# First version of a five-engine GNN layer with residual and layer norm: split float32r matmuls over 5 user groups, hand-placed semaphores

A Trainium2 kernel in raw Bass, reviewed for correctness before it was run.

## The reference

~~~python
import numpy as np
import jax
import jax.numpy as jnp
def _softmax(x, axis=-1):
    return jax.nn.softmax(x, axis=axis)
def _gelu(x):
    return jax.nn.gelu(x, approximate=True)
def _silu(x):
    return jax.nn.silu(x)
def _sigmoid(x):
    return jax.nn.sigmoid(x)
def _layernorm(x, axis=-1, eps=1e-05):
    m = jnp.mean(x, axis=axis, keepdims=True)
    v = jnp.var(x, axis=axis, keepdims=True)
    return (x - m) / jnp.sqrt(v + eps)
def _scatter_add(tgt, idx, src, axis=0):
    return tgt.at[idx].add(src)
def _segment_sum(src, seg, n):
    return jax.ops.segment_sum(src, seg, n)
kernel_name = 'mk_adj_resnorm_d1_adj_r2_6542ea'
def setup_inputs(seed: int=0):
    np.random.seed(seed)
    _w = jnp.asarray
    def _rec_inputs():
        import jax
        import jax.numpy as jnp
        _gk = jax.random.key(seed)
        x = -8.776e-05 + 1 * jax.random.normal(jax.random.fold_in(_gk, 1), (10000, 128), jnp.float32)
        _a = jax.random.bernoulli(jax.random.fold_in(_gk, 2), 0.0002, (10000, 10000))
        _a = jnp.logical_or(_a, jnp.eye(10000, dtype=bool))
        _af = _a.astype(jnp.float32)
        _af = _af * jax.random.uniform(jax.random.fold_in(_gk, 3), (10000, 10000), jnp.float32, 0.05, 1)
        adj = _af
        return (x, adj)
    x, adj = _rec_inputs()
    def _L0_gnn_setup():
        import jax, jax.numpy as jnp
        import numpy as np
        N_USER = 10000
        N_ITEM = 10000
        HID = 128
        key = jax.random.key(seed)
        k1, k2, k3, k4, k5, k6, k7 = jax.random.split(key, 7)
        scale = 1.0 / np.sqrt(HID)
        return {'user_feat': jax.random.normal(k1, (N_USER, HID), dtype=jnp.float32), 'item_feat': jax.random.normal(k2, (N_ITEM, HID), dtype=jnp.float32), 'adj': jax.random.uniform(k3, (N_USER, N_ITEM), dtype=jnp.float32), 'W_item': jax.random.uniform(k4, (HID, HID), dtype=jnp.float32, minval=-scale, maxval=scale), 'b_item': jax.random.uniform(k5, (HID,), dtype=jnp.float32, minval=-scale, maxval=scale), 'W_user': jax.random.uniform(k6, (HID, HID), dtype=jnp.float32, minval=-scale, maxval=scale), 'b_user': jax.random.uniform(k7, (HID,), dtype=jnp.float32, minval=-scale, maxval=scale)}
    _L0_gnn_all = _L0_gnn_setup()
    _L0_gnn_in = {k: v for k, v in _L0_gnn_all.items() if k in ('item_feat', 'W_item', 'b_item', 'W_user', 'b_user')}
    del _L0_gnn_all
    return {'x': x, 'adj': adj, 'L0_gnn_item_feat': _L0_gnn_in['item_feat'], 'L0_gnn_W_item': _L0_gnn_in['W_item'], 'L0_gnn_b_item': _L0_gnn_in['b_item'], 'L0_gnn_W_user': _L0_gnn_in['W_user'], 'L0_gnn_b_user': _L0_gnn_in['b_user']}
def reference(x, adj, L0_gnn_item_feat, L0_gnn_W_item, L0_gnn_b_item, L0_gnn_W_user, L0_gnn_b_user):
    import jax
    import jax.numpy as jnp
    def _L0_gnn_ref(user_feat, item_feat, adj, W_item, b_item, W_user, b_user):
        import jax, jax.numpy as jnp
        import numpy as np
        N_USER = 10000
        N_ITEM = 10000
        HID = 128
        h = item_feat @ W_item.T + b_item
        b = user_feat @ W_user.T + b_user
        return jax.nn.relu(adj @ h + b)
    x = _layernorm(x + _L0_gnn_ref(x, L0_gnn_item_feat, adj, L0_gnn_W_item, L0_gnn_b_item, L0_gnn_W_user, L0_gnn_b_user), axis=-1)
    return x
_drawn_inputs = setup_inputs
def setup_inputs(seed=0):
    import zlib
    import numpy as np
    out = dict(_drawn_inputs(seed))
    spreads = {}
    factors = {}
    for name, (base, spread) in spreads.items():
        noise = np.random.default_rng([zlib.crc32(name.encode()), seed]).standard_normal(out[name].shape)
        drawn = base * np.exp(spread * noise) if base else spread * noise
        out[name] = jnp.asarray(drawn.astype(out[name].dtype))
    for name, factor in factors.items():
        out[name] = (out[name] * factor).astype(out[name].dtype)
    return out
~~~

## The kernel

A first version; none has passed the check yet.

The kernel computes layernorm(x + relu(adj @ h + x @ W_user.T + b_user)), with h = item_feat @ W_item.T + b_item, keeping channels on partitions and users on the free axis. Every adjacency tile and every h tile is split into a rounded float32r part and its remainder, so three fast matmuls per tile give near-fp32 accuracy. Users run in five groups of 2000 that fill four PSUM banks. Computing h is woven into the first group, and each group's relu, transpose, statistics and store are woven into the next group's stream.

~~~python
from contextlib import ExitStack
import numpy as np
import concourse.bass as bass
from concourse import mybir
from concourse.alu_op_type import AluOpType as ALU
F32 = mybir.dt.float32
F32R = mybir.dt.float32r
ACT = mybir.ActivationFunctionType
USERS, ITEMS, HID, P = 10000, 10000, 128, 128
EPS = 1e-5
GROUPS = 5
GROUP_USERS = USERS // GROUPS
BANK = 512
BANKS = -(-GROUP_USERS // BANK)
WIDTH = [min(BANK, GROUP_USERS - n * BANK) for n in range(BANKS)]
FULL_TILES = ITEMS // P
TAIL = ITEMS - FULL_TILES * P
TAIL_ROWS = 3 * TAIL
LO_ROW = 2 * TAIL
H_TILES = FULL_TILES + 1
GROUP_ROWS = FULL_TILES * P + TAIL_ROWS
TAIL_STEP, X_STEP = FULL_TILES, FULL_TILES + 1
STEPS = FULL_TILES + 2
COUNTED = STEPS - 1
SLOTS = 4
BLOCKS = STEPS // SLOTS
GROUP_START = 0
FIRST_GROUP = 0
assert STEPS % SLOTS == 0 and TAIL_STEP // SLOTS == BLOCKS - 1
BATCH = BANK // HID
H_BATCHES = -(-H_TILES // BATCH)
CHUNK = 4 * BATCH
CHUNKS = -(-H_TILES // CHUNK)
SUBS = -(-GROUP_USERS // P)
SUB_USERS = [min(P, GROUP_USERS - s * P) for s in range(SUBS)]
SUBS_PER_BANK = BANK // P
STATS_BLOCKS = (2, 3)
MERGE_BLOCK, VAR_BLOCK, RSTD_BLOCK, SHIFT_BLOCK = 4, 5, 6, 7
NORM_BLOCKS = (8, 9)
STORE_BLOCK = 11
WOVEN = 10
def build(nc, adj_T, x_T, item_T, w_item_T, w_user_T, b_item, b_user, out):
    ctx = ExitStack()
    with ctx:
        def sb(name, shape, dtype=F32):
            return ctx.enter_context(nc.sbuf_tensor(name, shape, dtype))
        def sem(name):
            return ctx.enter_context(nc.semaphore(name))
        raw = sb("raw", [P, SLOTS, GROUP_USERS])
        hi = sb("hi", [P, SLOTS, GROUP_USERS], F32R)
        lo = sb("lo", [P, SLOTS, GROUP_USERS], F32R)
        h_hi = sb("h_hi", [P, H_TILES + 1, HID], F32R)
        h_lo = sb("h_lo", [P, H_TILES + 1, HID], F32R)
        h_tail = sb("h_tail", [TAIL_ROWS, HID], F32R)
        h_sum = sb("h_sum", [P, BATCH * HID])
        res = sb("res", [P, GROUP_USERS])
        stage = sb("stage", [P, 2, CHUNK * P])
        relu = stage[:, 0, 0:GROUP_USERS]
        norm = stage[:, 1, 0:SUBS * HID].rearrange("p (s c) -> p s c", c=HID)
        w_item = sb("w_item", [P, HID])
        w_user = sb("w_user", [P, HID])
        b_item_all = sb("b_item_all", [P, HID])
        b_user_col = sb("b_user_col", [HID, 1])
        ident = sb("ident", [P, P])
        stats = sb("stats", [P, SUBS, 6])
        moments = sb("moments", [P, SUBS, 2])
        std = sb("std", [P, SUBS])
        rstd = sb("rstd", [P, SUBS])
        shift = sb("shift", [P, SUBS])
        acc = ctx.enter_context(nc.psum_tensor("acc", [P, BANKS, BANK], F32))
        aux = ctx.enter_context(nc.psum_tensor("aux", [P, BANKS, BANK], F32))
        weights_loaded = sem("weights_loaded")
        biases_loaded = sem("biases_loaded")
        item_loaded = [sem(f"item_loaded{i}") for i in range(2)]
        raw_loaded = [sem(f"raw_loaded{j}") for j in range(SLOTS)]
        ident_ready = sem("ident_ready")
        moments_ready = sem("moments_ready")
        h_psum_done = sem("h_psum_done")
        h_sum_ready = sem("h_sum_ready")
        h_hi_ready = sem("h_hi_ready")
        h_lo_ready = sem("h_lo_ready")
        w_hi_ready = sem("w_hi_ready")
        w_lo_ready = sem("w_lo_ready")
        tail_stacked = sem("tail_stacked")
        hi_ready = sem("hi_ready")
        lo_ready = sem("lo_ready")
        step_done = sem("step_done")
        acc_done = sem("acc_done")
        relu_done = sem("relu_done")
        y_ready = sem("y_ready")
        transposed = sem("transposed")
        stats_taken = sem("stats_taken")
        merged = sem("merged")
        var_ready = sem("var_ready")
        std_ready = sem("std_ready")
        rstd_ready = sem("rstd_ready")
        shift_ready = sem("shift_ready")
        normed = sem("normed")
        out_stored = sem("out_stored")
        block = ctx.enter_context(nc.Block())
        def banks():
            return [(n, slice(n * BANK, n * BANK + WIDTH[n])) for n in range(BANKS)]
        @block.sync
        def _(sp):
            def load_items(c):
                lo_tile, hi_tile = c * CHUNK, min((c + 1) * CHUNK, H_TILES)
                sp.dma_start(stage[:, c % 2, 0:(hi_tile - lo_tile) * P],
                             item_T[:, lo_tile * P:hi_tile * P]).then_inc(item_loaded[c % 2], 16)
            def load_step(g, b, j, rows=P, first=False):
                if not first:
                    sp.wait_ge(lo_ready, g * STEPS + b * SLOTS + (j - SLOTS + 1))
                row = g * GROUP_ROWS + b * (SLOTS * P) + j * P
                sp.dma_start(raw[0:rows, j, :], adj_T[bass.ds(row, rows), :]).then_inc(raw_loaded[j], 16)
            def load_block(g, b, first=False):
                for j in range(SLOTS):
                    load_step(g, b, j, first=first)
            def load_last_block(g):
                b = BLOCKS - 1
                for j in range(SLOTS - 2):
                    load_step(g, b, j)
                load_step(g, b, SLOTS - 2, rows=TAIL_ROWS)
                sp.wait_ge(lo_ready, g * STEPS + (X_STEP - SLOTS + 1))
                sp.dma_start(raw[:, SLOTS - 1, :], x_T[bass.ds(g * P, P), :]).then_inc(raw_loaded[SLOTS - 1], 16)
            def store(e):
                sp.wait_ge(normed, e + 1)
                whole = SUBS - 1
                rows = out[bass.ds(e * GROUP_USERS, whole * P), :].rearrange("(s p) c -> p s c", p=P)
                sp.dma_start(rows, norm[:, 0:whole, :]).then_inc(out_stored, 16)
                sp.dma_start(out[bass.ds(e * GROUP_USERS + whole * P, SUB_USERS[whole]), :],
                             norm[0:SUB_USERS[whole], whole, :]).then_inc(out_stored, 16)
            load_items(0)
            load_block(0, 0, first=True)
            load_items(1)
            for c in range(2, CHUNKS):
                start = 1 if c == 2 else 4 * (c - 2)
                with sp.Fori(start, 4 * (c - 1)) as b:
                    load_block(0, b)
                sp.wait_ge(h_psum_done, 4 * (c - 1))
                load_items(c)
            with sp.Fori(4 * (CHUNKS - 2), BLOCKS - 1) as b:
                load_block(0, b)
            load_last_block(0)
            with sp.Fori(1, GROUPS) as g:
                with sp.Fori(0, STORE_BLOCK) as b:
                    load_block(g, b)
                store(g - 1)
                with sp.Fori(STORE_BLOCK, BLOCKS - 1) as b:
                    load_block(g, b)
                load_last_block(g)
            store(GROUPS - 1)
            sp.wait_ge(out_stored, 32 * GROUPS)
        @block.gpsimd
        def _(pool):
            pool.dma_start(b_item_all[:, :], b_item.partition_broadcast(P)).then_inc(biases_loaded, 16)
            pool.dma_start(b_user_col[:, :], b_user).then_inc(biases_loaded, 16)
            pool.memset(ident[:, :], 0.0).then_inc(ident_ready, 1)
            pool.wait_ge(ident_ready, 1)
            pool.affine_select(out=ident[:, :], in_=ident[:, :], compare_op=ALU.not_equal, fill=1.0,
                               base=0, pattern=[[-1, P]], channel_multiplier=1).then_inc(ident_ready, 1)
            pool.wait_ge(h_lo_ready, H_BATCHES)
            for row, part in ((0, h_hi), (TAIL, h_lo), (2 * TAIL, h_hi)):
                pool.dma_start(h_tail[row:row + TAIL, :], part[0:TAIL, FULL_TILES, :]).then_inc(tail_stacked, 16)
        @block.scalar
        def _(act):
            def round_step(g, b, j, rows=P, first=False):
                act.wait_ge(raw_loaded[j], g * (16 * BLOCKS) + b * 16 + 16)
                if b is not GROUP_START:
                    act.wait_ge(step_done, g * COUNTED + b * SLOTS + (j - SLOTS + 1))
                elif not first and j < SLOTS - 1:
                    act.wait_ge(step_done, g * COUNTED + (j - SLOTS + 2))
                act.activation(hi[0:rows, j, :], raw[0:rows, j, :], ACT.Copy).then_inc(hi_ready, 1)
            def round_block(g, b, first=False):
                for j in range(SLOTS):
                    round_step(g, b, j, first=first)
            def round_last_block(g):
                b = BLOCKS - 1
                for j in range(SLOTS - 2):
                    round_step(g, b, j)
                round_step(g, b, SLOTS - 2, rows=TAIL_ROWS)
                act.wait_ge(raw_loaded[SLOTS - 1], g * (16 * BLOCKS) + 16 * BLOCKS)
                act.wait_ge(step_done, g * COUNTED + (X_STEP - SLOTS + 1))
                act.activation(res[:, :], raw[:, SLOTS - 1, :], ACT.Copy)
                round_step(g, b, SLOTS - 1)
            def round_h(q, tiles=BATCH):
                act.wait_ge(h_sum_ready, q + 1)
                act.activation(h_hi[:, bass.ds(q * BATCH, tiles), :].rearrange("p t c -> p (t c)"),
                               h_sum[:, 0:tiles * HID], ACT.Copy).then_inc(h_hi_ready, 1)
            def relus(e):
                for n, cols in banks():
                    act.wait_ge(acc_done, e * BANKS + n + 1)
                    act.activation(relu[:, cols], acc[:, n, 0:WIDTH[n]], ACT.Relu,
                                   bias=b_user_col[:, 0:1]).then_inc(relu_done, 1)
            def take_root(e):
                act.wait_ge(var_ready, e + 1)
                act.activation(std[:, :], rstd[:, :], ACT.Sqrt).then_inc(std_ready, 1)
            def normalise(e, subs):
                if subs[0] == 0:
                    act.wait_ge(shift_ready, e + 1)
                    act.wait_ge(out_stored, 32 * e)
                for s in subs:
                    n, users = s // SUBS_PER_BANK, SUB_USERS[s]
                    col = (s % SUBS_PER_BANK) * P
                    done = act.activation(norm[0:users, s, :], aux[0:users, n, col:col + HID], ACT.Identity,
                                          bias=shift[0:users, s:s + 1], scale=rstd[0:users, s:s + 1])
                if s == SUBS - 1:
                    done.then_inc(normed, 1)
            act.dma_start(w_item[:, :], w_item_T).then_inc(weights_loaded, 16)
            act.dma_start(w_user[:, :], w_user_T).then_inc(weights_loaded, 16)
            act.preload_act_table(ACT.Sqrt)
            act.wait_ge(weights_loaded, 32)
            act.wait_ge(biases_loaded, 32)
            act.activation(h_hi[:, H_TILES, :], w_user[:, :], ACT.Copy).then_inc(w_hi_ready, 1)
            def round_block_and_h(b, first=False, tiles=BATCH):
                for j in range(SLOTS):
                    if j == SLOTS // 2:
                        round_h(b + 1, tiles)
                    round_step(0, b, j, first=first)
            round_h(0)
            round_block_and_h(0, first=True)
            with act.Fori(1, BLOCKS - 2) as b:
                round_block_and_h(b)
            round_block_and_h(BLOCKS - 2, tiles=H_TILES - (H_BATCHES - 1) * BATCH)
            round_last_block(0)
            with act.Fori(1, GROUPS) as g:
                e = g - 1
                for b in range(WOVEN):
                    for j in range(SLOTS):
                        if b == 0 and j == SLOTS - 1:
                            relus(e)
                        if b == VAR_BLOCK and j == SLOTS // 2:
                            take_root(e)
                        if b in NORM_BLOCKS and j == 0:
                            half = NORM_BLOCKS.index(b)
                            normalise(e, range(half * SUBS // 2, (half + 1) * SUBS // 2))
                        round_step(g, b, j)
                with act.Fori(WOVEN, BLOCKS - 1) as b:
                    round_block(g, b)
                round_last_block(g)
            relus(GROUPS - 1)
            take_root(GROUPS - 1)
            normalise(GROUPS - 1, range(SUBS))
        @block.vector
        def _(dve):
            def subtract_step(g, b, j):
                dve.wait_ge(hi_ready, g * STEPS + b * SLOTS + (j + 1))
                dve.tensor_tensor(lo[:, j, :], raw[:, j, :], hi[:, j, :].bitcast(F32),
                                  ALU.subtract).then_inc(lo_ready, 1)
            def subtract_block(g, b):
                for j in range(SLOTS):
                    subtract_step(g, b, j)
            def subtract_last_block(g):
                b = BLOCKS - 1
                for j in range(SLOTS - 2):
                    subtract_step(g, b, j)
                dve.wait_ge(hi_ready, g * STEPS + (TAIL_STEP + 1))
                third = slice(LO_ROW, LO_ROW + TAIL)
                dve.tensor_tensor(hi[third, SLOTS - 2, :], raw[third, SLOTS - 2, :],
                                  hi[third, SLOTS - 2, :].bitcast(F32), ALU.subtract).then_inc(lo_ready, 1)
                subtract_step(g, b, SLOTS - 1)
            def add_bias(q, bank, tiles=BATCH):
                dve.wait_ge(h_psum_done, q + 1)
                dve.tensor_tensor(h_sum[:, 0:tiles * HID].rearrange("p (t c) -> p t c", c=HID),
                                  aux[:, bank, 0:tiles * HID].rearrange("p (t c) -> p t c", c=HID),
                                  b_item_all[:, :].unsqueeze(1).to_broadcast([P, tiles, HID]),
                                  ALU.add).then_inc(h_sum_ready, 1)
            def subtract_h(q, tiles=BATCH):
                dve.wait_ge(h_hi_ready, q + 1)
                part = (slice(None), bass.ds(q * BATCH, tiles), slice(None))
                dve.tensor_tensor(h_lo[part].rearrange("p t c -> p (t c)"), h_sum[:, 0:tiles * HID],
                                  h_hi[part].rearrange("p t c -> p (t c)").bitcast(F32),
                                  ALU.subtract).then_inc(h_lo_ready, 1)
            def add_residual(e):
                for n, cols in banks():
                    dve.wait_ge(relu_done, e * BANKS + n + 1)
                    dve.tensor_tensor(res[:, cols], relu[:, cols], res[:, cols], ALU.add).then_inc(y_ready, 1)
            def take_stats(e, bank_list):
                for n in bank_list:
                    dve.wait_ge(transposed, e * BANKS + n + 1)
                    for s in range(n * SUBS_PER_BANK, (n + 1) * SUBS_PER_BANK):
                        users, col = SUB_USERS[s], (s % SUBS_PER_BANK) * P
                        done = dve.bn_stats(stats[0:users, s, :], aux[0:users, n, col:col + HID])
                    done.then_inc(stats_taken, 1)
            def await_stats(e):
                dve.wait_ge(stats_taken, (e + 1) * BANKS)
            def merge_stats(e):
                for s in range(SUBS):
                    done = dve.bn_aggr(moments[0:SUB_USERS[s], s, :], stats[0:SUB_USERS[s], s, :])
                done.then_inc(merged, 1)
            def guard_variance(e):
                dve.wait_ge(merged, e + 1)
                dve.tensor_scalar(rstd[:, :], moments[:, :, 1], EPS, None, ALU.add).then_inc(var_ready, 1)
            def invert_std(e):
                dve.wait_ge(std_ready, e + 1)
                dve.reciprocal(rstd[:, :], std[:, :]).then_inc(rstd_ready, 1)
            def make_shift(e):
                dve.wait_ge(rstd_ready, e + 1)
                dve.scalar_tensor_tensor(out=shift[:, :], in0=moments[:, :, 0], scalar=-1.0, in1=rstd[:, :],
                                         op0=ALU.mult, op1=ALU.mult).then_inc(shift_ready, 1)
            dve.memset(moments[:, :, :], 1.0).then_inc(moments_ready, 1)
            dve.wait_ge(moments_ready, 1)
            dve.wait_ge(w_hi_ready, 1)
            dve.wait_ge(biases_loaded, 32)
            dve.tensor_tensor(h_lo[:, H_TILES, :], w_user[:, :], h_hi[:, H_TILES, :].bitcast(F32),
                              ALU.subtract).then_inc(w_lo_ready, 1)
            def subtract_block_and_h(b, bank, tiles=BATCH):
                for j in range(SLOTS):
                    if j == 0:
                        add_bias(b + 1, bank, tiles)
                    if j == SLOTS // 2:
                        subtract_h(b + 1, tiles)
                    subtract_step(0, b, j)
            add_bias(0, 0)
            subtract_h(0)
            with dve.Fori(0, BLOCKS - 2, 2) as b:
                subtract_block_and_h(b, 1)
                subtract_block_and_h(b + 1, 0)
            subtract_block_and_h(BLOCKS - 2, 1, tiles=H_TILES - (H_BATCHES - 1) * BATCH)
            subtract_last_block(0)
            with dve.Fori(1, GROUPS) as g:
                e = g - 1
                for b in range(WOVEN):
                    if b in STATS_BLOCKS:
                        half = STATS_BLOCKS.index(b)
                        take_stats(e, range(half * BANKS // 2, (half + 1) * BANKS // 2))
                    if b == MERGE_BLOCK:
                        await_stats(e)
                    if b == VAR_BLOCK:
                        guard_variance(e)
                    if b == RSTD_BLOCK:
                        invert_std(e)
                    if b == SHIFT_BLOCK:
                        make_shift(e)
                    for j in range(SLOTS):
                        if b == 0 and j == SLOTS - 1:
                            add_residual(e)
                        subtract_step(g, b, j)
                        if b == MERGE_BLOCK and j == 0:
                            merge_stats(e)
                with dve.Fori(WOVEN, BLOCKS - 1) as b:
                    subtract_block(g, b)
                subtract_last_block(g)
            e = GROUPS - 1
            add_residual(e)
            take_stats(e, range(BANKS))
            await_stats(e)
            merge_stats(e)
            guard_variance(e)
            invert_std(e)
            make_shift(e)
        @block.tensor
        def _(pe):
            def multiply_h(q):
                chunk = q * BATCH // CHUNK
                if q * BATCH % CHUNK == 0:
                    pe.wait_ge(item_loaded[chunk % 2], 16 * (chunk // 2 + 1))
                if q >= 2:
                    pe.wait_ge(h_sum_ready, q - 1)
                for t in range(q * BATCH, min((q + 1) * BATCH, H_TILES)):
                    at = (t - chunk * CHUNK) * P
                    done = pe.matmul(aux[:, q % 2, (t % BATCH) * HID:(t % BATCH + 1) * HID],
                                     stage[:, chunk % 2, at:at + P], w_item[:, :], start=True, stop=True)
                done.then_inc(h_psum_done, 1)
            def multiply(n, j, weights, moving, start=False, stop=False, rows=P):
                return pe.matmul(acc[:, n, 0:WIDTH[n]], weights, moving[0:rows, j, n * BANK:n * BANK + WIDTH[n]],
                                 start=start, stop=stop)
            def multiply_step(g, k):
                j = k % SLOTS
                count = g * STEPS + (k + 1)
                w_hi, w_lo = h_hi[:, k, :], h_lo[:, k, :]
                if 0 < k < FULL_TILES:
                    pe.wait_ge(hi_ready, count)
                    for n in range(BANKS):
                        multiply(n, j, w_hi, hi)
                    for n in range(BANKS):
                        multiply(n, j, w_lo, hi)
                    pe.wait_ge(lo_ready, count)
                    for n in range(BANKS):
                        done = multiply(n, j, w_hi, lo)
                elif k == TAIL_STEP:
                    pe.wait_ge(lo_ready, count)
                    for n in range(BANKS):
                        done = multiply(n, j, h_tail[:, :], hi, rows=TAIL_ROWS)
                else:
                    pe.wait_ge(lo_ready, count)
                    for n in range(BANKS):
                        if k == 0 and g is not FIRST_GROUP:
                            pe.wait_ge(relu_done, g * BANKS + (n - BANKS + 1))
                        multiply(n, j, w_hi, hi, start=(k == 0))
                        multiply(n, j, w_lo, hi)
                        done = multiply(n, j, w_hi, lo, stop=(k == X_STEP))
                        if k == X_STEP:
                            done.then_inc(acc_done, 1)
                if k != X_STEP:
                    done.then_inc(step_done, 1)
            def transpose_banks(e):
                for n in range(BANKS):
                    pe.wait_ge(y_ready, e * BANKS + n + 1)
                    for s in range(n * SUBS_PER_BANK, (n + 1) * SUBS_PER_BANK):
                        users, col = SUB_USERS[s], (s % SUBS_PER_BANK) * P
                        done = pe.transpose(aux[0:users, n, col:col + HID], res[:, s * P:s * P + users], ident[:, :])
                    done.then_inc(transposed, 1)
            pe.wait_ge(weights_loaded, 32)
            pe.wait_ge(ident_ready, 2)
            multiply_h(0)
            multiply_h(1)
            for k in range(STEPS):
                if k % SLOTS == 0:
                    if k // SLOTS + 2 < H_BATCHES:
                        multiply_h(k // SLOTS + 2)
                    pe.wait_ge(h_lo_ready, min(k // SLOTS + 1, H_BATCHES))
                if k == TAIL_STEP:
                    pe.wait_ge(tail_stacked, 48)
                if k == X_STEP:
                    pe.wait_ge(w_lo_ready, 1)
                multiply_step(FIRST_GROUP, k)
            with pe.Fori(1, GROUPS) as g:
                for k in range(STEPS):
                    if k == SLOTS:
                        if_first = g - 1
                        transpose_banks(if_first)
                    multiply_step(g, k)
            transpose_banks(GROUPS - 1)
def kernel(x, adj, L0_gnn_item_feat, L0_gnn_W_item, L0_gnn_b_item, L0_gnn_W_user, L0_gnn_b_user):
    import concourse.bacc as bacc
    from concourse.bass_utils import run_bass_kernel_spmd
    def by_group(a_T):
        rows = a_T.shape[0]
        return np.ascontiguousarray(a_T.reshape(rows, GROUPS, GROUP_USERS).transpose(1, 0, 2)).reshape(
            GROUPS * rows, GROUP_USERS)
    adj_T = np.asarray(adj).T
    tail = adj_T[FULL_TILES * P:]
    item_T = np.zeros((HID, H_TILES * P), np.asarray(L0_gnn_item_feat).dtype)
    item_T[:, :ITEMS] = np.asarray(L0_gnn_item_feat).T
    arrays = {
        "adj_T": by_group(np.concatenate([adj_T, tail, tail])),
        "x_T": by_group(np.ascontiguousarray(np.asarray(x).T)),
        "item_T": item_T,
        "w_item_T": np.ascontiguousarray(np.asarray(L0_gnn_W_item).T),
        "w_user_T": np.ascontiguousarray(np.asarray(L0_gnn_W_user).T),
        "b_item": np.asarray(L0_gnn_b_item),
        "b_user": np.asarray(L0_gnn_b_user).reshape(HID, 1),
    }
    nc = bacc.Bacc("TRN2", target_bir_lowering=False, num_devices=1)
    ins = [nc.dram_tensor(name, a.shape, mybir.dt.from_np(a.dtype), kind="ExternalInput").ap()
           for name, a in arrays.items()]
    out = nc.dram_tensor("out", (USERS, HID), F32, kind="ExternalOutput").ap()
    build(nc, *ins, out)
    result = run_bass_kernel_spmd(nc, [arrays], core_ids=[0])
    return result.results[0]["out"]
~~~

## The check

The check is the build for the chip, then a run in the instruction-level simulator with its race detector on. The run must end, and the outputs must be finite and agree with the reference within bounds. The ways it can end:

A. it passes
B. a data race: two accesses to the same memory (SBUF, PSUM or DRAM) that nothing orders, a PSUM bank conflict among them
C. a semaphore race: a wait that different increments can meet, or an increment or clear that is not ordered with a wait and can change what the wait sees
D. deadlock or hang: instructions wait on each other for ever, whether the build finds the cycle, the simulator stops, or the run times out
E. NaN or inf turns up in an output or on the way
F. wrong values: finite, but they differ from the reference by more than the check allows
G. a read of memory that was never written or still holds another tile's data, or an access out of bounds
H. the build refuses the kernel: no space, an operand or instruction that the hardware rules do not allow, or a check of the builder such as low-precision accumulation
I. the chip stops the program with an error

## The review, before the run

**Slots `raw`, `hi`, `lo` (4 each, 80 steps per group).**
- `hi_ready` and `lo_ready` rise by 80 per group: 78 full tiles, the tail and x. `step_done` rises by 79, because X_STEP is not counted.
- SP reloads `raw` after `lo_ready >= g*80 + b*4 + j - 3`, which is exactly step k-4. At g=1, b=0, j=0 that is 77, step 76, the last user of slot 0.
- ACT rewrites `hi` after `step_done` for step k-4. At a group start, j=0..2 wait for `g*79 + j - 2`, which covers steps 76, 77 and 78.
- Slot 3 last held X_STEP and has no count. `relus(e)` stands before that `round_step` and waits for all four `acc_done` values, so the slot is covered.
- `lo` is guarded indirectly: DVE waits for `hi_ready`, which ACT raises only after PE left the slot. `raw_loaded[j]` has one DMA in flight and gains 320 per group, matching the wait.

**Tail.** `h_tail` holds hi, lo, hi in 16-row thirds. The moving rows are hi, hi, lo after DVE rewrites partitions 32..47 in place. PE waits for `lo_ready` and `tail_stacked >= 48`. Rows 48..127 are never read.

**h pipeline.**
- `multiply_h(q)` reuses an `aux` bank after `h_sum_ready >= q-1`, that is, after `add_bias(q-2)`.
- DVE's bank argument alternates 1, 0, and q=19 uses bank 1 with 3 tiles.
- Chunk reloads wait for `h_psum_done` of 4, 8 and 12. PE reaches those in blocks 1, 5 and 9, when SP has issued blocks through 3, 7 and 11. No cycle appears.
- `h_sum` is overwritten by `add_bias(q+1)` behind `subtract_h(q)` with no wait on `h_lo_ready`. ACT's read is covered by `h_hi_ready`. What remains is a write after a read on one in-order engine, not the unsafe read after write.

**PSUM.**
- `acc` and `aux` take 8 banks of 2 KiB, all of PSUM.
- Each `acc` bank gets `start` once at k=0 and `stop` at X_STEP. The next k=0 waits for `relu_done >= (g-1)*4 + n + 1`.
- DVE's `bn_stats` reads an `aux` bank only after its `transposed`. ACT reads only after `shift_ready`. The next transposes need `y_ready`, which follows the next `relus` and therefore the earlier `normalise`. No two engines share a bank at once.

**`res`, `relu`, `norm`.**
- ACT rewrites `res` after `step_done >= g*79 + 76`; transposes of group g-1 sit before step 4 of group g.
- `relu` and `norm` alias `stage`; `acc_done` follows every `multiply_h`.
- `norm` is rewritten after `out_stored >= 32*e`, the full count of both DMAs of every earlier store.

**Same-engine read after write.** The Trainium skill's "VectorE: DVE Perf Modes" page says program order does not make this safe. Identity building, memset, `bn_stats`, `bn_aggr`, reciprocal and shift each have their own semaphore and wait.

**Woven deadlock check.** Transposes precede step 4, and stats wait in blocks 2 and 3. Variance is in block 5 before ACT's j=2 root; normalisation is in blocks 8 and 9. SP's store waits for `normed` after issuing block 10. Each dependency points backwards.

**Uninitialised reads.** The last sub-tile has 80 users. `moments` is preset to 1.0, so full-width variance, root and shift read written bytes. Other uses of that sub-tile, the full-width reciprocal apart, are cut to 80 rows.

**Numerics and layout.** Both weight matrices are transposed correctly; `by_group` rows match `g*GROUP_ROWS` and end at 50160. Dropping lo×lo leaves an error near fp32 level. The statistics give population variance, as in the reference.

**Build.** SBUF needs about 207,620 bytes per partition. The Trainium skill's "SBUF — State Buffer" page leaves about 208 KiB (212,992), so it fits by some 5 KB. The float32r copies into `h_tail` are issued from GpSimd, where the "DMA: Bandwidth & Descriptors" page of the Trainium skill allows the cast that a float32r destination implies. All other matmul operands in float32r are written by ACT or DVE in that dtype.

**Least trust:** builder acceptance, namely the tight SBUF budget and the float32r operands. Next is the `h_sum` overwrite, should the detector want a wait there.

A 0.71, B 0.07, C 0.03, D 0.04, E 0.01, F 0.03, G 0.02, H 0.08, I 0.01

Forecast: A

## The result

The version failed with a data race.

~~~text
RaceCondition: Single-core race (core 0)
WRITE(h_sum) without proper synchronization with prior op READ(h_sum) which is DVE instruction #4, but this WRITE is only synchronized with DVE instructions through #3.
Prior Instruction I-915 : DVE TensorTensor wait:S[h_hi_ready]>=1 out=[dt.float32r@h_lo_set:[[10240, 128], [1, 512]]] in=[dt.float32@h_sum_set:[[512, 128], [1, 512]], dt.float32@h_hi_set:[[10240, 128], [1, 512]]] op=AluOpType.subtract  update:S[h_lo_ready]++1
Current Instruction I-924 : DVE TensorTensor wait:S[h_psum_done]>=R[DVE_tmp_921] out=[dt.float32@h_sum_set:[[512, 128], [1, 512]]] in=[dt.float32@aux_set+512:[[2048, 128], [1, 512]], dt.float32@b_item_all_set:[[128, 128], [0, 4], [1, 128]]] op=AluOpType.add  update:S[h_sum_ready]++1
~~~

## The repair

A later version passed the same check. Against the failing version:

~~~diff
--- before.py
+++ after.py
@@ -26,6 +26,7 @@
 BLOCKS = STEPS // SLOTS
 GROUP_START = 0
 FIRST_GROUP = 0
+FIRST_BATCH = 0
 assert STEPS % SLOTS == 0 and TAIL_STEP // SLOTS == BLOCKS - 1
 BATCH = BANK // HID
 H_BATCHES = -(-H_TILES // BATCH)
@@ -258,6 +259,8 @@
                                   hi[third, SLOTS - 2, :].bitcast(F32), ALU.subtract).then_inc(lo_ready, 1)
                 subtract_step(g, b, SLOTS - 1)
             def add_bias(q, bank, tiles=BATCH):
+                if q is not FIRST_BATCH:
+                    dve.wait_ge(h_lo_ready, q)
                 dve.wait_ge(h_psum_done, q + 1)
                 dve.tensor_tensor(h_sum[:, 0:tiles * HID].rearrange("p (t c) -> p t c", c=HID),
                                   aux[:, bank, 0:tiles * HID].rearrange("p (t c) -> p t c", c=HID),
@@ -309,8 +312,8 @@
                     if j == SLOTS // 2:
                         subtract_h(b + 1, tiles)
                     subtract_step(0, b, j)
-            add_bias(0, 0)
-            subtract_h(0)
+            add_bias(FIRST_BATCH, 0)
+            subtract_h(FIRST_BATCH)
             with dve.Fori(0, BLOCKS - 2, 2) as b:
                 subtract_block_and_h(b, 1)
                 subtract_block_and_h(b + 1, 0)
~~~

## Which parts matter

Each of these was run through the same check:

- only the part of the repair at lines 29 to 29 (from `assert STEPS % SLOTS == 0 and TAIL_STEP // SLOTS == BLOCKS - 1`) of the failing version: failed with a data race, as before
- the repair without its part at lines 261 to 261 (from `dve.wait_ge(h_psum_done, q + 1)`) of the failing version: failed with a data race, as before
- the repair without its part at lines 312 to 313 (from `add_bias(0, 0)`) of the failing version: passed the check

## Why

`h_sum` is a single buffer of four tiles used for every h batch. `add_bias(q)` writes it, ACT's `round_h(q)` reads it into `h_hi`, and DVE's `subtract_h(q)` reads it once more into `h_lo`. The next `add_bias` then overwrites it.

The overwrite waits for one thing only, `dve.wait_ge(h_psum_done, q + 1)`. That wait concerns the matmul result in `aux`, not the old contents of `h_sum`. `subtract_h` reports its completion with `.then_inc(h_lo_ready, 1)`, but only PE and GpSimd wait on that semaphore. DVE never does.

The numbers in the message can be counted out. Counting engine operations and leaving the waits aside, DVE runs:
- #1: `dve.memset(moments[:, :, :], 1.0)`.
- #2: the subtract that ends in `.then_inc(w_lo_ready, 1)`.
- #3: `add_bias(0, 0)`.
- #4: `subtract_h(0)`. Its wait is `S[h_hi_ready]>=1` and it reads `h_sum_set`, as the message prints for the prior instruction.

The next operation is the first in the `dve.Fori` body, `add_bias(b + 1, bank, tiles)` with bank 1. The message shows a write of `h_sum`, an input at `aux_set+512` (bank 1) and a wait value held in a register, which agrees.

"Only synchronized with DVE instructions through #3" also follows. Operation #4 waited for `h_hi_ready`. ACT raised it in `round_h(0)` after waiting for `h_sum_ready >= 1`, which is the increment on #3. So the chain through ACT returns to DVE at #3.

The other wait, `h_psum_done >= 2`, adds nothing. PE raises it from `multiply_h(1)`, whose wait on DVE is under `if q >= 2`. Nothing names the completion of #4, and the detector does not accept queue order on one engine in its place.

Read through, later trips have the same gap. `multiply_h(q)` itself waits for `h_sum_ready >= q - 1`, and PE's earlier waits reach no DVE operation as late as `subtract_h(q-1)`. The steps between `subtract_h(q-1)` and `add_bias(q)` wait on ACT work that depends on `add_bias(q-1)` and on older steps. The tool stopped at the first pair, so those trips are not run.

The effective repair line is `dve.wait_ge(h_lo_ready, q)` in `add_bias`. Each `subtract_h` adds one, so the value q means batches 0 to q-1 have been read. It cannot deadlock, because `subtract_h(q-1)` precedes `add_bias(q)` in DVE's own code and does not depend on it. This is a cure: the wait rests on the reader's completion, and no access is hidden from the checker.

The runs of parts agree. The repair without this part at line 261 fails as before. Adding only `FIRST_BATCH = 0` also fails as before; the constant merely supplies the name for the guard `if q is not FIRST_BATCH:`. The repair without the changes to `add_bias(0, 0)` and `subtract_h(0)` passes. `FIRST_BATCH` is 0, so those calls are a matter of naming.

A bare wait without the guard, at q = 0 a wait for zero, would need no constant; that form is not run. The evidence does not settle whether the overlap can corrupt data on silicon.

## On a chip

Nothing shown settles it. The Trainium skill's "VectorE: DVE Perf Modes" page measures a same-engine read after write as stale without a semaphore, but gives no measurement of a write after a read, which is the case here. Both operations walk `h_sum` in the same ascending order on an in-order engine, so harm looks doubtful from the code; if it came, `h_lo` would be computed from the next batch's values.

## The review in hindsight

The review found the exact place and chose another letter. It wrote that "`h_sum` is overwritten by `add_bias(q+1)` behind `subtract_h(q)` with no wait on `h_lo_ready`", then closed the suspicion with "What remains is a write after a read on one in-order engine, not the unsafe read after write." It gave B 0.07.

The unchecked assumption was that queue order on one engine counts as ordering for the race detector. The skill page it relied on says that read after write is unsafe; it does not say that write after read is safe. The check asks whether anything orders the two accesses.

The code could have shown that no wait does. Following each wait of `add_bias(1, 1)` backwards, `h_psum_done >= 2` comes from `multiply_h(1)`, which has no DVE wait. The earlier `h_hi_ready >= 1` leads back to `h_sum_ready`, the increment on `add_bias(0)`. No path reaches the increment on `subtract_h(0)`, and no DVE line waits on `h_lo_ready`.

Its statement that ACT's read is covered by `h_hi_ready` was right: that wait precedes `subtract_h`, and the detector named only the DVE read. Its closing remark, "should the detector want a wait there", described the failure. Most of the weight lay on A, at 0.71. The doubts put first were the SBUF budget and the operand dtypes, under H at 0.08, and the build accepted both.

## What to carry to other kernels

When one engine reads a single-buffered tile and then writes it again, look for a wait on that engine that leads back to the reader's own completion. The race detector did not take program order on DVE in its place, even for a write after a read. Trace each wait in front of the overwrite to the increment behind it: here one led to PE and one to the previous write, and neither to the read. If the reader already raises a semaphore for another engine, that semaphore can carry the missing wait, at the count this read brings it to; check every other reader of the tile as well.
